# Splitting the second plus-point product around the first group statistics, and reordering the ScalarE start-up sequence for images 1 and 2

A Trainium2 kernel in raw Bass, reviewed for correctness before it was run.

## The reference

~~~python
import numpy as np
import jax
import jax.numpy as jnp
def _softmax(x, axis=-1):
    return jax.nn.softmax(x, axis=axis)
def _gelu(x):
    return jax.nn.gelu(x, approximate=True)
def _silu(x):
    return jax.nn.silu(x)
def _sigmoid(x):
    return jax.nn.sigmoid(x)
def _layernorm(x, axis=-1, eps=1e-05):
    m = jnp.mean(x, axis=axis, keepdims=True)
    v = jnp.var(x, axis=axis, keepdims=True)
    return (x - m) / jnp.sqrt(v + eps)
def _scatter_add(tgt, idx, src, axis=0):
    return tgt.at[idx].add(src)
def _segment_sum(src, seg, n):
    return jax.ops.segment_sum(src, seg, n)
kernel_name = 'mk_conv_preact_d2_conv_nchw256_r2_5adcac'
def setup_inputs(seed: int=0):
    np.random.seed(seed)
    _w = jnp.asarray
    def _rec_inputs():
        import jax
        import jax.numpy as jnp
        _gk = jax.random.key(seed)
        x = -0.0003929 + 0.9999 * jax.random.normal(jax.random.fold_in(_gk, 1), (16, 128, 32, 32), jnp.float32)
        return x
    x = _rec_inputs()
    def _L0_conv_setup():
        import jax, jax.numpy as jnp
        import numpy as np
        from jax import lax
        BN_EPS = 1e-05
        key = jax.random.key(seed)
        ks = jax.random.split(key, 4)
        B, C1, H, W = (16, 128, 32, 32)
        E, C2, K = (4, 128, 3)
        x = jax.random.normal(ks[0], (B, C1, H, W), dtype=jnp.float32)
        w_route = jax.random.normal(ks[1], (E, C1), dtype=jnp.float32) * 0.02
        b_route = jnp.zeros((E,), dtype=jnp.float32)
        w_experts = jax.random.normal(ks[2], (E, C2, C1, K, K), dtype=jnp.float32) * 0.02
        bn_gamma = jnp.ones((C2,), dtype=jnp.float32)
        bn_beta = jnp.zeros((C2,), dtype=jnp.float32)
        bn_mean = jnp.zeros((C2,), dtype=jnp.float32)
        bn_var = jnp.ones((C2,), dtype=jnp.float32)
        return {'x': x, 'w_route': w_route, 'b_route': b_route, 'w_experts': w_experts, 'bn_gamma': bn_gamma, 'bn_beta': bn_beta, 'bn_mean': bn_mean, 'bn_var': bn_var}
    _L0_conv_all = _L0_conv_setup()
    _L0_conv_in = {k: v for k, v in _L0_conv_all.items() if k in ('w_route', 'b_route', 'w_experts', 'bn_gamma', 'bn_beta', 'bn_mean', 'bn_var')}
    del _L0_conv_all
    def _L1_conv_setup():
        import jax, jax.numpy as jnp
        import numpy as np
        key = jax.random.key(seed)
        kx, kw = jax.random.split(key)
        x = jax.random.normal(kx, (32, 128, 56, 56), dtype=jnp.float32)
        W = jax.random.normal(kw, (128, 128, 3, 3), dtype=jnp.float32)
        return {'x': x, 'W': W}
    _L1_conv_all = _L1_conv_setup()
    _L1_conv_in = {k: v for k, v in _L1_conv_all.items() if k in ('W',)}
    del _L1_conv_all
    return {'x': x, 'L0_conv_w_route': _L0_conv_in['w_route'], 'L0_conv_b_route': _L0_conv_in['b_route'], 'L0_conv_w_experts': _L0_conv_in['w_experts'], 'L0_conv_bn_gamma': _L0_conv_in['bn_gamma'], 'L0_conv_bn_beta': _L0_conv_in['bn_beta'], 'L0_conv_bn_mean': _L0_conv_in['bn_mean'], 'L0_conv_bn_var': _L0_conv_in['bn_var'], 'L1_conv_W': _L1_conv_in['W']}
def reference(x, L0_conv_w_route, L0_conv_b_route, L0_conv_w_experts, L0_conv_bn_gamma, L0_conv_bn_beta, L0_conv_bn_mean, L0_conv_bn_var, L1_conv_W):
    import jax
    import jax.numpy as jnp
    def _L0_conv_ref(x, w_route, b_route, w_experts, bn_gamma, bn_beta, bn_mean, bn_var):
        import jax, jax.numpy as jnp
        import numpy as np
        from jax import lax
        BN_EPS = 1e-05
        pooled = jnp.mean(x, axis=(2, 3))
        routing = jax.nn.sigmoid(pooled @ w_route.T + b_route)
        E, Co, Ci, kh, kw = w_experts.shape
        w = w_experts.reshape(E * Co, Ci, kh, kw)
        pad = kh // 2
        y = lax.conv_general_dilated(x, w, window_strides=(1, 1), padding=[(pad, pad), (pad, pad)], dimension_numbers=('NCHW', 'OIHW', 'NCHW'))
        B, _, Ho, Wo = y.shape
        y = y.reshape(B, E, Co, Ho, Wo)
        out = jnp.einsum('beohw,be->bohw', y, routing)
        inv = bn_gamma / jnp.sqrt(bn_var + BN_EPS)
        out = out * inv[None, :, None, None] + (bn_beta - bn_mean * inv)[None, :, None, None]
        return jax.nn.silu(out)
    def _L1_conv_ref(x, W):
        import jax, jax.numpy as jnp
        import numpy as np
        Wb = jnp.sign(W)
        out = jax.lax.conv_general_dilated(x, Wb, window_strides=(1, 1), padding=((1, 1), (1, 1)), rhs_dilation=(1, 1), dimension_numbers=('NCHW', 'OIHW', 'NCHW'), feature_group_count=1)
        return out
    def _gn(v, G=32, eps=1e-05):
        B_, C_, H_, W_ = v.shape
        g = v.reshape(B_, G, C_ // G, H_, W_)
        m = jnp.mean(g, axis=(2, 3, 4), keepdims=True)
        s = jnp.var(g, axis=(2, 3, 4), keepdims=True)
        return ((g - m) / jnp.sqrt(s + eps)).reshape(v.shape)
    def _ln_c(v, eps=1e-06):
        m = jnp.mean(v, axis=1, keepdims=True)
        s = jnp.var(v, axis=1, keepdims=True)
        return (v - m) / jnp.sqrt(s + eps)
    def _ln_t(v, eps=1e-05):
        m = jnp.mean(v, axis=-1, keepdims=True)
        s = jnp.var(v, axis=-1, keepdims=True)
        return (v - m) / jnp.sqrt(s + eps)
    def _to_tokens(v):
        B_, C_, H_, W_ = v.shape
        return v.reshape(B_, C_, H_ * W_).transpose(0, 2, 1)
    def _from_tokens(t, like):
        B_, C_, H_, W_ = like.shape
        return t.transpose(0, 2, 1).reshape(B_, C_, H_, W_)
    x = x + _L0_conv_ref(_gn(x), L0_conv_w_route, L0_conv_b_route, L0_conv_w_experts, L0_conv_bn_gamma, L0_conv_bn_beta, L0_conv_bn_mean, L0_conv_bn_var)
    x = x + _L1_conv_ref(_gn(x), L1_conv_W)
    return x
_drawn_inputs = setup_inputs
def setup_inputs(seed=0):
    import zlib
    import numpy as np
    out = dict(_drawn_inputs(seed))
    spreads = {'L0_conv_b_route': (0.0, 0.381),
     'L0_conv_bn_gamma': (1.0, 0.2),
     'L0_conv_bn_beta': (0.0, 0.1),
     'L0_conv_bn_mean': (0.0, 0.1),
     'L0_conv_bn_var': (1.0, 0.2)}
    factors = {'L0_conv_w_route': 52.774}
    for name, (base, spread) in spreads.items():
        noise = np.random.default_rng([zlib.crc32(name.encode()), seed]).standard_normal(out[name].shape)
        drawn = base * np.exp(spread * noise) if base else spread * noise
        out[name] = jnp.asarray(drawn.astype(out[name].dtype))
    for name, factor in factors.items():
        out[name] = (out[name] * factor).astype(out[name].dtype)
    return out
~~~

## The kernel before

This version passed the check below.

Parts that the change does not touch are left out, as marked.

~~~python
from contextlib import ExitStack
import numpy as np
import concourse.bass as bass
from concourse import mybir
F32 = mybir.dt.float32
F16 = mybir.dt.float16
I32 = mybir.dt.int32
ALU = mybir.AluOpType
ACT = mybir.ActivationFunctionType
B, C, H, W = 16, 128, 32, 32
E, K = 4, 3
HW = H * W
GSIZE = 4
PH = H + 2
KCO = K * C
BANK = 512
GN_EPS = 1e-5
BN_EPS = 1e-5
ACT_SCALE = 256.0
TILES, TROWS = H // 4, 4
POINTS = 6
M1, M2, P1, P2, P0, PINF = range(POINTS)
INVERSE_SCALE = -1.0 / 6.0
K_ZERO, K_INF = -1.5, -6.0
P1_SUM = 6.0
G0, G2, G1 = 0, 1, 2
KX_ORDER = (1, 0, 2)
KX_PLACE = {kx: n for n, kx in enumerate(KX_ORDER)}
DIRECT_PARTS = ((G1, 0, 1), (G1, 1, 3), (G0, 0, 3), (G2, 0, 3))
SLOT_ROW = {G0: 0, G1: 1, G2: 2}
TAP_ORDER = (4, 3, 5, 1, 0, 2, 7, 6, 8)
MID, IN = 0, 1
LAG = 3
CHAINS = B + LAG
LATE = 1
LAST_TILES = 6
LAST_ROWS = LAST_TILES * TROWS
LAST_REST = H - LAST_ROWS + 1
LAST_SCALE = 64.0
RING = 3
QUARTERS = 4
WARM = (40, 8, 15, 26)
FIRST_MIX = tuple((p, x) for p in range(4) for x in (1, 2, 3))
P_GAMMA, P_BETA, P_MEAN, P_VAR, P_WROUTE, P_BROUTE, P_COLS = 0, 1, 2, 3, 4, 8, 12
def build(nc, x, w_experts, w_sign, params, out):
# ... lines 46 to 49 left out
    with ExitStack() as ctx:
        def sb(name, shape, dt=F32):
            return ctx.enter_context(nc.sbuf_tensor(name, shape, dt))
        def psum(name, shape):
            return ctx.enter_context(nc.psum_tensor(name, shape, F32))
        def sem(name):
            return ctx.enter_context(nc.semaphore(name))
        X = sb("X", [C, B, PH, W])
        we = sb("we", [C, K, K, E, C])
        U = [sb(f"U{p}", [C, K, KCO]) for p in range(RING)]
        UM = [sb(f"UM{p}", [C, 4, KCO]) for p in range(2)]
# ... lines 61 to 64 left out
        V = [sb(f"V{p}", [C, TILES, POINTS, W]) for p in range(2)]
# ... lines 66 to 126 left out
        pb = psum("pb", [C, TILES, 2, W])
        pa = psum("pa", [C, TILES, 2, W])
        pe_ = psum("pe_", [C, TILES, 2, W])
        pc = psum("pc", [C, 2, BANK])
# ... lines 131 to 220 left out
        ND = 1
        DVE_RESIDUAL = (0, B - 1)
# ... lines 223 to 248 left out
        def nine(u):
            return u[:].rearrange("p g (k n) -> p (g k) n", k=K)
        def tap_weights(row, kx):
            return row[:, KX_PLACE[kx] * C:(KX_PLACE[kx] + 1) * C]
        def direct_bank(i):
            return (pc, pd)[i + 2 - ND]
# ... lines 255 to 272 left out
        def logits(c):
            return flat3(pa[:])[:, 0:E] if c == 0 else small_bank(c)[:, 128 + E * c:128 + E * (c + 1)]
        def dma_added_before(i):
            return sum(1 for j in range(i % 2, i, 2) if j not in DVE_RESIDUAL)
# ... lines 277 to 335 left out
        def _(pool):
# ... lines 337 to 350 left out
                g.dma_start(out_v[i, :, :], ev[i % 2][:], accum_op=ALU.add).then_inc(out_added[i % 2], 16)
            g.memset(nhalf[:], -0.5).then_inc(zeroed, 1)
            g.memset(ones16[:], 1.0).then_inc(zeroed, 1)
            g.memset(ones[:], 1.0).then_inc(zeroed, 1)
            g.memset(epsilon[:, 0:1], GN_EPS / ACT_SCALE ** 2).then_inc(zeroed, 1)
            g.iota(gdist[:], [[GSIZE, C // GSIZE], [0, GSIZE]], base=0, channel_multiplier=-1) \
             .then_inc(gdist_ready, 1)
            g.memset(xn[:, 0:PH:PH - 1, :], 0.0).then_inc(zeroed, 1)
            g.memset(epsilon[:, 1:2], GN_EPS / LAST_SCALE ** 2).then_inc(zeroed, 1)
            pool.wait_ge(gmat_ready, 1)
            g.iota(gdist[:], [[1, C]], base=0, channel_multiplier=-1).then_inc(gdist_ready, 1)
            pool.wait_ge(zeroed, 1)
            pool.wait_ge(bn_ve_ready, 1)
            g.tensor_tensor(bn_rs[:], bn_ve[:], nhalf[:, 0:1], ALU.pow).then_inc(bn_rs_ready, 1)
            for c in range(LAG):
                power(c)
            for t in range(ND):
                if t not in DVE_RESIDUAL:
                    residual(t)
            for t in range(1, B + 1):
                power(t + LAG - 1)
                if 0 <= t - 2 < B - LATE:
                    add_output(t - 2)
                if ND <= t < B and t not in DVE_RESIDUAL:
                    residual(t)
        @block.tensor
        def _(pe):
            mm_ = nc.tensor.matmul
            def warm(products):
                for n in range(products):
                    mm_(pd[:, 0, 0:C], ones16[:], ones16[:], start=True, stop=True)
            def first_group_mean():
                pe.wait_ge(agg_ready, 1)
                mm_(gnm(0, IN), gneg[:], agg[0][:, 0:1], start=True, stop=True).then_inc(gnm_ready, 1)
            def wait_bank(c):
                if c > 2:
                    wait(pe, nbias_mid_ready, c - LAG)
                    pe.wait_ge(nbias_in_ready, 1)
                    pe.wait_ge(centre_ready, 2 * (min(c, B) - 1))
                    pe.wait_ge(dev_ready, min(c, B) - 1)
                    pe.wait_ge(th_ready, min(c, B))
            def group_mean(c):
                k = cols(c)[0]
                if k == IN:
                    pe.wait_ge(nm_in_ready, c + 1)
                else:
                    pe.wait_ge(nm_mid_ready, c - LAG + 1)
                wait_bank(c)
                mm_(gnm(c, k), gmat[:], nm(c, k), start=True, stop=True).then_inc(gnm_ready, 1)
            def group_var(c):
                k = cols(c)[0]
                if c == 0:
                    pe.wait_ge(first_spread_ready, 1)
                else:
                    pe.wait_ge(spread_ready, columns_to(c))
                    if c < LAG:
                        pe.wait_ge(centre_ready, 2 * c)
                data = first_spread_col[:] if c == 0 else spread(c, k)
                mm_(gvar(c, k), gmat[:], data, start=True, stop=True).then_inc(gvar_ready, 1)
            def group_stats(c):
                if c < B:
                    pe.wait_ge(nm_in_ready, c + 1)
                pe.wait_ge(nm_mid_ready, c - LAG + 1)
                pe.wait_ge(spread_ready, columns_to(c))
                wait_bank(c)
                step = 1 if c < B else 3
                mm_(gstats(c, 0, 4, step), gmat[:], stats[:, c, 0:4:step], start=True, stop=True).then_inc(gvar_ready, 1)
            def route_logits(i):
                pe.wait_ge(pooled_ready, i + 1)
                mm_(logits(i), ones[:], pooled[:, i, :], start=True, stop=True).then_inc(logits_ready, 1)
            def direct_part(i, part, half, some=slice(None)):
                slot, a, b = DIRECT_PARTS[part]
                taps = KX_ORDER[a:b]
                ky = SLOT_ROW[slot]
                last = part == len(DIRECT_PARTS) - 1
                if half == 0:
                    pe.wait_ge(xn_top_ready, 1)
                else:
                    pe.wait_ge(xn_ready, 1)
                pe.wait_ge(mixed, mixed_to(part, E - 1))
                r0, r1 = reach(ky, half * (H // 2), (half + 1) * (H // 2), H)
                rows = direct_bank(i)[:, half, :].rearrange("p (h w) -> p h w", w=W)
                for kx in taps[some]:
                    c0, c1 = reach(kx, 0, W, W)
                    mm = mm_(rows[:, r0 - half * (H // 2):r1 - half * (H // 2), c0:c1],
                             tap_weights(U[i % RING][:, slot, :], kx),
                             xn[:, r0 + ky:r1 + ky, c0 + kx - 1:c1 + kx - 1],
                             start=(part == 0), stop=(last and kx == taps[-1]))
                if last and kx == taps[-1]:
                    mm.then_inc(direct_ready, 1)
            def point(t, bank, j, k, weights):
                for n, kx in enumerate(KX_ORDER):
                    c0, c1 = reach(kx, 0, W, W)
                    mm = mm_(bank[:, :, j, c0:c1], tap_weights(weights, kx),
                             V[t % 2][:, :, k, c0 + kx - 1:c1 + kx - 1], start=(n == 0), stop=(n == K - 1))
                return mm
            def minus_points(t):
                r = rank(t)
                pe.wait_ge(v_ready, 5 * r + 2)
                wait(pe, minus_ready, r)
                for j, k in enumerate((M1, M2)):
                    pe.wait_ge(kernel_ready, 4 * r + k + 1)
                    mm = point(t, pb, j, k, UM[t % 2][:, k, :])
                mm.then_inc(m_ready, 1)
            def plus_point(t, j):
                r = rank(t)
                k = (P1, P2)[j]
                pe.wait_ge(v_ready, 5 * r + 4)
                wait(pe, sums_ready, 2 * r)
                pe.wait_ge(kernel_ready, 4 * r + k + 1)
                mm = point(t, pa, j, k, UM[t % 2][:, k, :])
                if j == 1:
                    mm.then_inc(m_ready, 1)
            def end_points(t):
                r = rank(t)
                pe.wait_ge(v_ready, 5 * r + 5)
                wait(pe, y_ready, 4 * r)
                for j, (k, slot) in enumerate(((P0, G0), (PINF, G2))):
                    mm = point(t, pe_, j, k, U[t % RING][:, slot, :])
                mm.then_inc(m_ready, 1)
            def product(i, part, tap, first, last):
                ky, kx = tap // K, tap % K
                r0, r1 = reach(ky, first // W, last // W, H)
                c0, c1 = reach(kx, 0, W, W)
                rows = pc[:, first // BANK, 0:last - first].rearrange("p (h w) -> p h w", w=W)
                mm = mm_(rows[:, r0 - first // W:r1 - first // W, c0:c1], ws[:, tap * C:(tap + 1) * C],
                         plane((hi, lo)[part], i)[:, r0 + ky - 1:r1 + ky - 1, c0 + kx - 1:c1 + kx - 1],
                         start=(part == 0 and tap == TAP_ORDER[0]), stop=(part == 1 and tap == TAP_ORDER[-1]))
                if part == 1 and tap == TAP_ORDER[-1]:
                    mm.then_inc(conv_ready, 1)
            def sign_half(i, part, half, taps=TAP_ORDER):
                if part == 0:
                    pe.wait_ge(hi_ready, 1 if i == half == 0 else his(i))
                    if half == 0:
                        wait(pe, evacuated, min(i, B - LATE))
                else:
                    pe.wait_ge(lo_ready, i + 1)
                for tap in taps:
                    product(i, part, tap, half * BANK, (half + 1) * BANK)
            def last_pair(part, n):
                r = rank(B)
                bank, points = ((pb, (M1, M2)), (pa, (P1, P2)), (pe_, (P0, PINF)))[n]
                if part == 0:
                    pe.wait_ge(last_hi_ready, n + 1)
                    if n == 0:
                        pe.wait_ge(sign_points_ready, 4)
                        pe.wait_ge(minus_ready, r)
                    elif n == 1:
                        pe.wait_ge(sums_ready, 2 * r)
                    else:
                        pe.wait_ge(y_ready, 4 * r + 2)
                else:
                    pe.wait_ge(last_lo_ready, n + 1)
                for j, k in enumerate(points):
                    weights = ws[:, (k - P0) * 2 * KCO:((k - P0) * 2 + 1) * KCO] if k >= P0 else wpoint[:, k, :]
                    for m, kx in enumerate(KX_ORDER):
                        c0, c1 = reach(kx, 0, W, W)
                        mm = mm_(bank[:, 0:LAST_TILES, j, c0:c1], weights[:, kx * C:(kx + 1) * C],
                                 last_points((hi, lo)[part])[:, :, k, c0 + kx - 1:c1 + kx - 1],
                                 start=(part == j == m == 0), stop=(part == j == 1 and m == K - 1))
                if part == 1:
                    mm.then_inc(last_m_ready, 1)
            def last_residual():
                pe.wait_ge(silu_ready, 1)
                pe.wait_ge(eye_ready, 1)
                pe.wait_ge(h_ready, h_before(B - 1) + 2)
                mm_(pd[:, 0, 0:(H - LAST_ROWS) * W], eye[:], img(B - 1)[:, LAST_ROWS * W:HW], start=True, stop=False)
            def last_direct(part):
                (pe.wait_ge(last_hi_ready, 4) if part == 0 else pe.wait_ge(last_lo_ready, 4))
                rows = pd[:, 0, 0:(H - LAST_ROWS) * W].rearrange("p (h w) -> p h w", w=W)
                for tap in TAP_ORDER:
                    ky, kx = tap // K, tap % K
                    r0, r1 = reach(ky, LAST_ROWS, H, H)
                    c0, c1 = reach(kx, 0, W, W)
                    first = r0 + ky - 1 - (LAST_ROWS - 1)
                    mm = mm_(rows[:, r0 - LAST_ROWS:r1 - LAST_ROWS, c0:c1], ws[:, tap * C:(tap + 1) * C],
                             last_rest((hi, lo)[part])[:, first:first + r1 - r0, c0 + kx - 1:c1 + kx - 1],
                             start=False, stop=(part == 1 and tap == TAP_ORDER[-1]))
                if part == 1:
                    mm.then_inc(last_m_ready, 1)
            def sign_conv_last():
                for n in range(2):
                    last_pair(0, n)
                    last_pair(1, n)
                last_direct(0)
                last_direct(1)
                last_pair(0, 2)
                last_pair(1, 2)
            pe.wait_ge(zeroed, 2)
            warm(WARM[0])
            pe.wait_ge(zeroed, 3)
            pe.wait_ge(gmat_ready, 2)
            first_group_mean()
            warm(WARM[1])
            group_var(0)
            warm(WARM[2])
            route_logits(0)
            warm(WARM[3])
            direct_part(0, 0, 0)
            direct_part(0, 0, 1)
            direct_part(0, 1, 0, slice(0, 1))
            group_mean(1)
            direct_part(0, 1, 0, slice(1, 2))
            group_var(1)
            direct_part(0, 1, 1)
            direct_part(0, 2, 0, slice(0, 1))
            route_logits(1)
            group_mean(2)
            direct_part(0, 2, 0, slice(1, 3))
            direct_part(0, 2, 1, slice(0, 1))
            group_var(2)
            direct_part(0, 2, 1, slice(1, 3))
            direct_part(0, 3, 0, slice(0, 2))
            route_logits(2)
            direct_part(0, 3, 0, slice(2, 3))
            direct_part(0, 3, 1)
            for t in range(1, B + 1):
                c = t + LAG - 1
                if t < B:
                    minus_points(t)
                    if t > 1:
                        group_stats(c)
                        sign_half(t - 2, 1, 1, TAP_ORDER[-1:])
                    plus_point(t, 0)
                    if t == 1:
                        group_stats(c)
                    plus_point(t, 1)
                    end_points(t)
                if t == 1:
                    pe.wait_ge(ws_ready, 1)
                if t == B:
                    sign_conv_last()
                elif t == B - 1:
                    sign_half(t - 1, 0, 0)
                    sign_half(t - 1, 0, 1, TAP_ORDER[:5])
                    group_mean(c + 1)
                    sign_half(t - 1, 0, 1, TAP_ORDER[5:])
                    sign_half(t - 1, 1, 0, TAP_ORDER[:5])
                    last_residual()
                    group_var(c + 1)
                    sign_half(t - 1, 1, 0, TAP_ORDER[5:])
                    sign_half(t - 1, 1, 1)
                else:
                    sign_half(t - 1, 0, 0)
                    sign_half(t - 1, 0, 1)
                    if c < B:
                        route_logits(c)
                    sign_half(t - 1, 1, 0)
                    sign_half(t - 1, 1, 1, TAP_ORDER[:-1])
        @block.scalar
        def _(act):
            activation = nc.scalar.activation
            def mean_in(i):
                act.wait_ge(x_loaded[i], 16)
                wait(act, nm_in_ready, i)
                activation(junk["mean"][:], img(i), ACT.Identity, scale=-1.0 / HW,
                           accum_out=nm(i, IN)).then_inc(nm_in_ready, 1)
            def var_in(i):
                act.wait_ge(nm_in_ready, i + 1)
                wait(act, var_in_ready, i)
                activation(junk["var"][:], img(i), ACT.Square, bias=nm(i, IN),
                           accum_out=var[:, i, IN:IN + 1]).then_inc(var_in_ready, 1)
            def mean_mid(i):
                c = i + LAG
                act.wait_ge(silu_ready, silus(i))
                activation(nm(c, MID), ysum[:, i:i + 1], ACT.Identity, bias=nm(i, IN),
                           scale=-1.0 / HW).then_inc(nm_mid_ready, 1)
            def var_mid(i):
                c = i + LAG
                wait_h(act, i)
                act.wait_ge(nm_mid_ready, i + 1)
                wait(act, var_mid_ready, i)
                activation(junk["mid"][:], img(i), ACT.Square, bias=nm(c, MID),
                           accum_out=var[:, c, MID:MID + 1]).then_inc(var_mid_ready, 1)
            def last_mean():
                i, c = B - 1, CHAINS - 1
                act.wait_ge(silu_ready, silus(i) - 1)
                activation(last_nm[:], ysum[:, i:i + 1], ACT.Identity, bias=nm(i, IN),
                           scale=-1.0 / HW).then_inc(last_nm_ready, 1)
                act.wait_ge(silu_ready, silus(i))
                act.wait_ge(last_nm_ready, 1)
                activation(nm(c, MID), last_ysum[:], ACT.Identity, bias=last_nm[:, 0:1],
                           scale=-1.0 / HW).then_inc(nm_mid_ready, 1)
            def last_variance():
                i, c = B - 1, CHAINS - 1
                act.wait_ge(nm_mid_ready, i + 1)
                for half in range(2):
                    act.wait_ge(h_ready, h_before(i) + half + 1)
                    wait(act, var_mid_ready, i + half)
                    activation(junk["mid"][:, 0:BANK], img(i)[:, half * BANK:(half + 1) * BANK], ACT.Square,
                               bias=nm(c, MID),
                               accum_out=(var[:, c, MID:MID + 1], last_var[:])[half]).then_inc(var_mid_ready, 1)
                    if half == 0:
                        squares(c)
                        act.wait_ge(dev2_ready, c)
                        act.wait_ge(var_mid_ready, i + 1)
                        activation(last_spread[:], dev2[:, c, MID:MID + 1], ACT.Identity, bias=var[:, c, MID:MID + 1],
                                   scale=float(HW)).then_inc(last_spread_ready, 1)
                act.wait_ge(last_spread_ready, 1)
                act.wait_ge(var_mid_ready, i + 2)
                activation(spread(c, MID), last_spread[:], ACT.Identity,
                           bias=last_var[:, 0:1]).then_inc(spread_ready, 1)
            def squares(c):
                a, b = cols(c)
                if not in_one(c):
                    act.wait_ge(gnm_ready, gnm_chain(c))
                if c == CHAINS - 1:
                    act.wait_ge(last_gm_ready, 1)
                if b > IN:
                    act.wait_ge(nm_in_ready, c + 1)
                if a == MID:
                    act.wait_ge(nm_mid_ready, c - LAG + 1)
                if in_one(c):
                    act.wait_ge(base_ready, 1)
                    activation(dev2[:, c, a:b], stats[:, c, a:b], ACT.Square, bias=base[:, 0:1]).then_inc(dev2_ready, 1)
                else:
                    activation(dev2[:, c, a:b], gnm(c, a), ACT.Square, bias=nm(c, a),
# ... lines 668 to 676 left out
            def deviation(c):
                if c < B:
                    act.wait_ge(nm_in_ready, c + 1)
                    activation(dev[:, c:c + 1], gnm(c, IN), ACT.Identity, bias=nm(c, IN), scale=-1.0) \
                        .then_inc(dev_ready, 1)
            def deviations(c):
                squares(c)
                deviation(c)
                add_variance(c, IN)
            def variance(c):
                k = cols(c)[0]
                last = c == CHAINS - 1
# ... lines 689 to 712 left out
            def centring(i):
                if in_one(i):
                    act.wait_ge(gvar_ready, i + 1)
                else:
                    act.wait_ge(gnm_ready, gnm_chain(i))
                for n, factor in enumerate((1.0, P1_SUM)):
                    activation(centre[:, i, n:n + 1], gnm(i, IN), ACT.Copy, scale=-factor).then_inc(centre_ready, 1)
            def pads(i):
# ... lines 721 to 741 left out
                    act.wait_ge(m_ready, 3 * (rank(i - RING) + 1))
                elif i - RING >= 0:
                    act.wait_ge(direct_ready, 2 * (i - RING + 1))
                for part in range(len(DIRECT_PARTS)):
                    act.wait_ge(we_loaded[part], 16)
                activation(nine(U[i % RING]), expert(0), ACT.Copy,
                           scale=route[:, i, 0:1]).then_inc(mix_first, 1)
            def mix_first_part(i, part):
                act.wait_ge(route_ready, i + 1)
                act.wait_ge(we_loaded[part], 16)
                activation(kernel_part(U[i % RING], part), expert_part(0, part), ACT.Copy,
                           scale=route[:, i, 0:1]).then_inc(mix_first, 1)
            def sign_weights():
                act.wait_ge(ws_loaded, 16)
                activation(ws[:], ws_raw[:], ACT.Sign).then_inc(ws_ready, 1)
            def copy_minus(t):
                r = rank(t)
                act.wait_ge(m_ready, 3 * r + 1)
                wait(act, sums_ready, 2 * r)
                activation(minus[:], flat3(pb[:]), ACT.Copy).then_inc(minus_ready, 1)
            def silu(i):
                if i == 0:
                    act.wait_ge(bn_ready, 5)
                if i < ND:
                    act.wait_ge(direct_ready, 2 * (i + 1))
                    activation(flat3(y[i % 2][:]), flat(direct_bank(i)[:]), ACT.Silu, bias=bn_shift[:, 0:1],
                               scale=bn_direct[:, 0:1], accum_out=ysum[:, i:i + 1]).then_inc(silu_ready, 1)
                elif i < B - 1:
                    act.wait_ge(y_ready, 4 * (rank(i) + 1))
                    activation(flat3(y[i % 2][:]), flat3(y[i % 2][:]), ACT.Silu, bias=bn_shift[:, 0:1],
                               scale=bn_tiles[:, 0:1], accum_out=ysum[:, i:i + 1]).then_inc(silu_ready, 1)
                else:
                    for half in range(2):
                        act.wait_ge(y_ready, 4 * rank(i) + 4 + 2 * half)
                        part = flat3(y[i % 2][:, half * (TILES // 2):(half + 1) * (TILES // 2), :, :])
                        activation(part, part, ACT.Silu, bias=bn_shift[:, 0:1], scale=bn_tiles[:, 0:1],
                                   accum_out=(ysum[:, i:i + 1], last_ysum[:])[half]).then_inc(silu_ready, 1)
            def split_hi(i):
                c = i + LAG
                act.wait_ge(nbias_mid_ready, i + 1)
                if i >= 2:
                    act.wait_ge(conv_ready, 2 * (i - 1))
                for first, last in ((0, H // 2 + 1), (H // 2 + 1, H)) if i == 0 else ((0, H),):
                    activation(plane(hi, i)[:, first:last, :], img(i).rearrange("p (h w) -> p h w", h=H)[:, first:last, :],
                               ACT.Identity, bias=nbias[:, c, MID:MID + 1], scale=rstd[:, c, MID:MID + 1]) \
                        .then_inc(hi_ready, 1)
            def split_hn(i):
                c = i + LAG
                wait(act, lo_ready, i)
                activation(hn[:], img(i), ACT.Identity, bias=nbias[:, c, MID:MID + 1],
                           scale=rstd[:, c, MID:MID + 1]).then_inc(hn_ready, 1)
            def last_hi():
                c = CHAINS - 1
                act.wait_ge(rstd_ready, c + 1)
                act.wait_ge(conv_ready, 2 * (B - 2))
                for n, k in enumerate((M1, P1, P0)):
                    act.wait_ge(last_v_ready, (2, 4, 5)[n])
                    activation(last_points(hi)[:, :, k:k + 2, :], V[0][:, 0:LAST_TILES, k:k + 2, :], ACT.Copy,
                               scale=rstd[:, c, MID:MID + 1]).then_inc(last_hi_ready, 1)
                activation(last_rest(hi), xn[:, LAST_ROWS:H + 1, :], ACT.Copy,
                           scale=rstd[:, c, MID:MID + 1]).then_inc(last_hi_ready, 1)
            def last_copy_minus():
                act.wait_ge(last_m_ready, 1)
                act.wait_ge(sums_ready, 2 * rank(B))
                activation(minus[:, 0:LAST_TILES * 2 * W], flat3(pb[:])[:, 0:LAST_TILES * 2 * W],
                           ACT.Copy).then_inc(last_minus_ready, 1)
            def last_direct_out():
                act.wait_ge(last_m_ready, 3)
                activation(last_out, pd[:, 0, 0:(H - LAST_ROWS) * W], ACT.Copy,
                           scale=1.0 / LAST_SCALE).then_inc(last_out_ready, 1)
                act.wait_ge(last_out_ready, 1)
                act.dma_start(out_v[B - 1, :, LAST_ROWS * W:HW], last_out).then_inc(stored, 16)
            def evacuate(i):
                act.wait_ge(conv_ready, 2 * (i + 1))
                if i >= 2:
                    act.wait_ge(out_added[i % 2], 16 * (i // 2))
                activation(ev[i % 2][:], flat(pc[:]), ACT.Copy, scale=1.0 / ACT_SCALE).then_inc(evacuated, 1)
            for q in (1, 3):
                act.dma_start(quarter(q), x_quarters[0, q, :, :]).then_inc(x_quarter_loaded[q], 16)
            act.wait_ge(zeroed, 1)
            activation(warm_out[:], nhalf[:, 0:1], ACT.Silu)
            act.wait_ge(zeroed, 6)
            bias(0, IN)
            routing(0)
            mix_first_part(0, 0)
            normalise_rows(0, H // 2 + 1, H)
            mix_first_part(0, 1)
            mean_in(1)
            mix_first_part(0, 2)
            var_in(1)
            mix_first_part(0, 3)
            deviations(1)
            centring(1)
            pads(1)
            variance(1)
            mean_in(2)
            pooled_plane(1)
            var_in(2)
            routing(1)
            mix(1)
            deviations(2)
            centring(2)
            pads(2)
            variance(2)
            mean_in(3)
            pooled_plane(2)
            var_in(3)
            routing(2)
            mix(2)
            sign_weights()
            silu(0)
            mean_mid(0)
            squares(LAG)
            add_variance(LAG, IN)
            var_mid(0)
            add_variance(LAG, MID)
            copy_minus(1)
            for t in range(1, B):
                c = t + LAG - 1
                if t > 1:
                    var_mid(t - 1)
                    add_variance(c, MID)
                variances(c)
                if t > 1:
                    copy_minus(t)
                    evacuate(t - 2)
                deviation(c)
                if c < B:
                    centring(c)
                    pads(c)
                bias(c, MID)
                split_hi(t - 1)
                if c < B:
                    pooled_plane(c)
                split_hn(t - 1)
                if t == 1:
                    silu(t)
                    mean_mid(t)
                if t > 1:
                    silu(t)
                if 1 < t < B - 1:
                    mean_mid(t)
                if c + 1 < B:
                    mean_in(c + 1)
                if c + 1 < B:
                    var_in(c + 1)
                if c + 1 < CHAINS - 1:
                    squares(c + 1)
                if c + 1 < B:
                    add_variance(c + 1, IN)
                if c < B:
                    routing(c)
                    mix(c)
            last_mean()
            last_variance()
            variance(CHAINS - 1)
            last_hi()
            evacuate(B - 2)
            last_copy_minus()
            last_direct_out()
        @block.vector
        def _(dve):
            v = nc.vector
            def group_matrix():
                dve.wait_ge(gdist_ready, 1)
                v.tensor_scalar(gge[:], gdist[:], -float(GSIZE - 1), 1.0 / GSIZE, ALU.is_ge, ALU.mult) \
                 .then_inc(gge_ready, 1)
                dve.wait_ge(gge_ready, 1)
                v.scalar_tensor_tensor(out=gmat[:], in0=gdist[:], scalar=0.0, in1=gge[:], op0=ALU.is_le,
                                       op1=ALU.mult).then_inc(gmat_ready, 1)
                dve.wait_ge(gmat_ready, 1)
                v.tensor_scalar(gneg[:], gmat[:], -1.0, None, ALU.mult).then_inc(gmat_ready, 1)
            def parameters():
                dve.wait_ge(prm_loaded, 16)
                v.tensor_scalar(bn_ve[:], prm[:, P_VAR:P_VAR + 1], BN_EPS, None, ALU.add).then_inc(bn_ve_ready, 1)
                v.tensor_scalar(bshare[:], prm[:, P_BROUTE:P_BROUTE + E], 1.0 / C, None, ALU.mult) \
                 .then_inc(route_prm_ready, 1)
                v.tensor_scalar(wroute[:], prm[:, P_WROUTE:P_WROUTE + E], -1.0 / ACT_SCALE, None, ALU.mult) \
                 .then_inc(route_prm_ready, 1)
            def bn_factor():
                dve.wait_ge(bn_rs_ready, 1)
                v.tensor_tensor(bn_full[:], bn_rs[:], prm[:, P_GAMMA:P_GAMMA + 1], ALU.mult).then_inc(bn_ready, 1)
            def bn_scales():
                dve.wait_ge(bn_ready, 1)
                v.tensor_tensor(bn_mscale[:], bn_full[:], prm[:, P_MEAN:P_MEAN + 1], ALU.mult).then_inc(bn_ready, 1)
                v.tensor_scalar(bn_direct[:], bn_full[:], 1.0 / ACT_SCALE, None, ALU.mult).then_inc(bn_ready, 1)
                v.tensor_scalar(bn_tiles[:], bn_full[:], 0.5 * INVERSE_SCALE / ACT_SCALE, None, ALU.mult) \
                 .then_inc(bn_ready, 1)
            def bn_offset():
                dve.wait_ge(bn_ready, 2)
                v.tensor_tensor(bn_shift[:], prm[:, P_BETA:P_BETA + 1], bn_mscale[:], ALU.subtract) \
                 .then_inc(bn_ready, 1)
            def part_stats(i, n):
                size = HW // parts[i].shape[1]
# ... lines 936 to 1002 left out
            def kernel_rows(i, sign):
                if i < ND or i >= B:
                    return
                u, um, r = U[i % RING], UM[i % 2], rank(i)
                first = M1 if sign < 0 else P1
                dve.wait_ge(even_ready, 2 * r + 1)
# ... lines 1009 to 1052 left out
            def inverse_sums(t):
                r = rank(t)
                dve.wait_ge(minus_ready, r + 1)
                dve.wait_ge(m_ready, 3 * r + 2)
                v.tensor_tensor(flat3(sums[:]), flat3(pa[:]), minus[:], ALU.add).then_inc(sums_ready, 1)
                v.tensor_tensor(flat3(diffs[:]), flat3(pa[:]), minus[:], ALU.subtract).then_inc(sums_ready, 1)
            def inverse_inner(t):
                r, yt = rank(t), y[t % 2]
# ... lines 1061 to 1143 left out
            def last_low_parts():
                c = CHAINS - 1
                dve.wait_ge(rstd_ready, c + 1)
                dve.wait_ge(sign_points_ready, 4)
                for n, k in enumerate((M1, P1, P0)):
                    dve.wait_ge(last_hi_ready, n + 1)
                    dve.wait_ge(last_v_ready, (2, 4, 5)[n])
# ... lines 1151 to 1157 left out
            def last_inverse():
                n, scale = LAST_TILES * 2 * W, INVERSE_SCALE / LAST_SCALE
                dve.wait_ge(last_minus_ready, 1)
                dve.wait_ge(last_m_ready, 2)
                v.tensor_tensor(flat3(sums[:])[:, 0:n], flat3(pa[:])[:, 0:n], minus[:, 0:n], ALU.add) \
                 .then_inc(last_sums_ready, 1)
                v.tensor_tensor(flat3(diffs[:])[:, 0:n], flat3(pa[:])[:, 0:n], minus[:, 0:n], ALU.subtract) \
                 .then_inc(last_sums_ready, 1)
                sm, df, yt = sums[:, 0:LAST_TILES], diffs[:, 0:LAST_TILES], y[0][:, 0:LAST_TILES]
# ... lines 1167 to 1253 left out
def kernel(x, L0_conv_w_route, L0_conv_b_route, L0_conv_w_experts, L0_conv_bn_gamma, L0_conv_bn_beta,
# ... lines 1255 to 1260 left out
    arrays = {
        "x": lay(x),
        "w_experts": lay(np.transpose(np.asarray(L0_conv_w_experts), (2, 3, 4, 0, 1))[:, :, list(KX_ORDER)]),
        "w_sign": lay(np.transpose(np.asarray(L1_conv_W), (1, 2, 3, 0))),
        "params": lay(np.concatenate(params, axis=1)),
    }
    nc = bacc.Bacc("TRN2", target_bir_lowering=False, num_devices=1)
    args = [nc.dram_tensor(n, a.shape, mybir.dt.from_np(a.dtype), kind="ExternalInput").ap() for n, a in arrays.items()]
    out = nc.dram_tensor("out", (B, C, H, W), F32, kind="ExternalOutput").ap()
# ... lines 1270 to 1273 left out
~~~

## The change

The change tightens the start-up of the pipelined Winograd convolution. On TensorE, the P2 product is issued in two pieces, so its first tap runs ahead of `group_stats(3)` and fills the wait for those statistics. On ScalarE, the deviation step of chain 1 and the variance steps of chains 1 and 2 move ahead of less urgent work (`mix_first_part(0, 3)`, `centring(1)`, `pads`), so that GpSimd can start the reciprocal roots earlier. The arithmetic is meant to stay the same.

~~~diff
--- before.py
+++ after.py
@@ -437,13 +437,14 @@
                              xn[:, r0 + ky:r1 + ky, c0 + kx - 1:c1 + kx - 1],
                              start=(part == 0), stop=(last and kx == taps[-1]))
                 if last and kx == taps[-1]:
                     mm.then_inc(direct_ready, 1)
-            def point(t, bank, j, k, weights):
-                for n, kx in enumerate(KX_ORDER):
+            def point(t, bank, j, k, weights, taps=KX_ORDER):
+                for kx in taps:
                     c0, c1 = reach(kx, 0, W, W)
                     mm = mm_(bank[:, :, j, c0:c1], tap_weights(weights, kx),
-                             V[t % 2][:, :, k, c0 + kx - 1:c1 + kx - 1], start=(n == 0), stop=(n == K - 1))
+                             V[t % 2][:, :, k, c0 + kx - 1:c1 + kx - 1], start=(kx == KX_ORDER[0]),
+                             stop=(kx == KX_ORDER[-1]))
                 return mm
             def minus_points(t):
                 r = rank(t)
                 pe.wait_ge(v_ready, 5 * r + 2)
@@ -451,16 +452,16 @@
                 for j, k in enumerate((M1, M2)):
                     pe.wait_ge(kernel_ready, 4 * r + k + 1)
                     mm = point(t, pb, j, k, UM[t % 2][:, k, :])
                 mm.then_inc(m_ready, 1)
-            def plus_point(t, j):
+            def plus_point(t, j, taps=KX_ORDER):
                 r = rank(t)
                 k = (P1, P2)[j]
                 pe.wait_ge(v_ready, 5 * r + 4)
                 wait(pe, sums_ready, 2 * r)
                 pe.wait_ge(kernel_ready, 4 * r + k + 1)
-                mm = point(t, pa, j, k, UM[t % 2][:, k, :])
-                if j == 1:
+                mm = point(t, pa, j, k, UM[t % 2][:, k, :], taps)
+                if j == 1 and taps[-1] == KX_ORDER[-1]:
                     mm.then_inc(m_ready, 1)
             def end_points(t):
                 r = rank(t)
                 pe.wait_ge(v_ready, 5 * r + 5)
@@ -571,11 +572,12 @@
                     if t > 1:
                         group_stats(c)
                         sign_half(t - 2, 1, 1, TAP_ORDER[-1:])
                     plus_point(t, 0)
+                    plus_point(t, 1, KX_ORDER[:1])
                     if t == 1:
                         group_stats(c)
-                    plus_point(t, 1)
+                    plus_point(t, 1, KX_ORDER[1:])
                     end_points(t)
                 if t == 1:
                     pe.wait_ge(ws_ready, 1)
                 if t == B:
@@ -828,22 +830,22 @@
             mix_first_part(0, 1)
             mean_in(1)
             mix_first_part(0, 2)
             var_in(1)
+            deviations(1)
             mix_first_part(0, 3)
-            deviations(1)
+            variance(1)
             centring(1)
             pads(1)
-            variance(1)
             mean_in(2)
             pooled_plane(1)
             var_in(2)
             routing(1)
             mix(1)
             deviations(2)
             centring(2)
+            variance(2)
             pads(2)
-            variance(2)
             mean_in(3)
             pooled_plane(2)
             var_in(3)
             routing(2)
~~~

## The check

The check is the build for the chip, then a run in the instruction-level simulator with its race detector on. The run must end, and the outputs must be finite and agree with the reference within bounds. The ways it can end:

A. it passes
B. a data race: two accesses to the same memory (SBUF, PSUM or DRAM) that nothing orders, a PSUM bank conflict among them
C. a semaphore race: a wait that different increments can meet, or an increment or clear that is not ordered with a wait and can change what the wait sees
D. deadlock or hang: instructions wait on each other for ever, whether the build finds the cycle, the simulator stops, or the run times out
E. NaN or inf turns up in an output or on the way
F. wrong values: finite, but they differ from the reference by more than the check allows
G. a read of memory that was never written or still holds another tile's data, or an access out of bounds
H. the build refuses the kernel: no space, an operand or instruction that the hardware rules do not allow, or a check of the builder such as low-precision accumulation
I. the chip stops the program with an error

## The review, before the run

**ScalarE start-up, chain 1 (highest risk).** The new order is `var_in(1)`, `deviations(1)`, `mix_first_part(0, 3)`, `variance(1)`, `centring(1)`, `pads(1)`. Each step needs its producers traced.

- `deviations(1)` needs `gnm_ready` from `group_mean(1)`. TensorE reaches that after `direct_part(0, 1, 0, slice(0, 1))`, which needs the mix of parts 0 and 1 only. ScalarE has already issued parts 0, 1 and 2, so moving part 3 later closes no cycle here.
- `add_variance(1, IN)`, inside `deviations(1)`, supplies `spread_ready` for `group_var(1)`.
- The body of `variance(1)` is not shown. Its role is still clear: it follows `group_var` everywhere, selects something by `last = c == CHAINS - 1` (there are two epsilon columns), and feeds `power(c)` on GpSimd, which cannot read PSUM. It therefore consumes `gvar(1, IN)` and must wait for `gvar_ready >= 2`. `group_var(0)` gives the first increment and `group_var(1)` the second.
- `group_var(1)` is unchanged. Besides `spread_ready` it has `if c < LAG: pe.wait_ge(centre_ready, 2 * c)`, so with c = 1 it waits for `centre_ready >= 2`.

**Who raises `centre_ready`.** Only `centring(i)` does in the code shown, twice per call, and its first call on ScalarE is `centring(1)`. The bank guard confirms that chain 0 contributes nothing. `wait_bank(c)` asks for `2 * (min(c, B) - 1)`, which is 4 at c = 3, exactly the sum of `centring(1)` and `centring(2)`. The neighbouring `dev_ready` wait of `min(c, B) - 1` counts from chain 1 in the same way. So `centre_ready` is 0 until `centring(1)` runs.

This closes a cycle. ScalarE stands in `variance(1)` waiting for `gvar_ready` 2. TensorE stands in `group_var(1)` waiting for `centre_ready` 2. The two increments sit in `centring(1)`, which is now behind `variance(1)` in ScalarE's in-order stream. Before the change `centring(1)` came first, so the wait was met.

The TensorE wait has a purpose. `centring` reads `gnm(i, IN)` from PSUM while `group_var` writes `gvar`, apparently in the same small bank. The Trainium skill's PSUM page says that such accesses from two engines collide per bank and quadrant.

**Chain 2.** The order is `deviations(2)`, `centring(2)`, `variance(2)`, `pads(2)`. `group_var(2)` needs `centre_ready >= 4`, and `centring(2)` still precedes `variance(2)`. This one is sound.

**Split of `plus_point`.**

- Flags: `KX_ORDER = (1, 0, 2)`. The piece `KX_ORDER[:1]` holds kx = 1 and gets `start`. The piece `KX_ORDER[1:]` ends at kx = 2 and gets `stop`. This matches the former n-based flags, and default calls are unchanged.
- Counts: `m_ready` rises only when `j == 1 and taps[-1] == KX_ORDER[-1]`, so once per t. The first piece ends at kx = 1 and adds nothing. The total stays three per Winograd image.
- Accumulation: `pa` is 8·2·32 = 512 fp32, one bank. The `start` of j = 1 clears bits after j = 0 has finished. `group_stats(3)` lands between the pieces, but `pa` is wholly occupied by points at that time, and the old order already put these statistics between j = 0 and j = 1. They must lie in another bank.
- Waits: the first piece asks for `kernel_ready >= 4` before `group_stats(3)`. P1 and P2 appear to come from one `kernel_rows(1, +)` call, so nothing there should need those statistics. This is the second doubtful place, and it lies later in the run than the cycle above.

**Numerics, shapes and reads.** Operands and tap order are unchanged, there are no new buffers, and the moved ScalarE steps use the same slices.

Least trust: `variance(1)` ahead of `centring(1)`, against the `centre_ready` wait in `group_var`.

Chances: A 3%, B 2%, C 1%, D 92%, E 0.5%, F 0.5%, G 0.5%, H 0.3%, I 0.2%.

Forecast: D.

## The result

The version deadlocked.

~~~text
DeadlockException: Deadlock detected!
simulate(): machine quiescent with 17 timeline(s) still parked — deadlock:
  core 0 I-139: parked on SemWait { wait: SyncWait { sync_type: semaphore, id: 150, ant_name: Some("ve_ready"), wait_mode: sem_ge_imm, wait_value: Some(1), wait_reg: None }, receive_overhead_ns: 35 }
  core 0 I-141: parked on DeviceAcquire { device: Engine { engine: Pool, component: WAIT_STAGE }, role: OTHER, parts: DeviceParts { mask: 65535, mode: 0 } }
  core 0 I-143: parked on DeviceAcquire { device: Engine { engine: Pool, component: WAIT_STAGE }, role: OTHER, parts: DeviceParts { mask: 65535, mode: 0 } }
  core 0 I-145: parked on DeviceAcquire { device: Engine { engine: Pool, component: WAIT_STAGE }, role: OTHER, parts: DeviceParts { mask: 65535, mode: 0 } }
  core 0 I-1803: parked on SemWait { wait: SyncWait { sync_type: semaphore, id: 149, ant_name: Some("gvar_ready"), wait_mode: sem_ge_imm, wait_value: Some(2), wait_reg: None }, receive_overhead_ns: 8 }
  core 0 I-1805: parked on DeviceAcquire { device: Engine { engine: Activation, component: WAIT_STAGE }, role: OTHER, parts: DeviceParts { mask: 65535, mode: 0 } }
  core 0 I-1806: parked on DeviceAcquire { device: Engine { engine: Activation, component: WAIT_STAGE }, role: OTHER, parts: DeviceParts { mask: 65535, mode: 0 } }
  core 0 I-1808: parked on DeviceAcquire { device: Engine { engine: Activation, component: WAIT_STAGE }, role: OTHER, parts: DeviceParts { mask: 65535, mode: 0 } }
  core 0 I-1810: parked on DeviceAcquire { device: Engine { engine: Activation, component: WAIT_STAGE }, role: OTHER, parts: DeviceParts { mask: 65535, mode: 0 } }
  core 0 I-2896: parked on SemWait { wait: SyncWait { sync_type: semaphore, id: 154, ant_name: Some("zr_ready"), wait_mode: sem_ge_imm, wait_value: Some(1), wait_reg: None }, receive_overhead_ns: 7 }
  core 0 I-2898: parked on DeviceAcquire { device: Engine { engine: DVE, component: WAIT_STAGE }, role: OTHER, parts: DeviceParts { mask: 65535, mode: 0 } }
  core 0 I-363: parked on DeviceAcquire { device: Engine { engine: PE, component: WAIT_STAGE }, role: OTHER, parts: DeviceParts { mask: 65535, mode: 0 } }
  core 0 I-363: parked on SemWait { wait: SyncWait { sync_type: semaphore, id: 164, ant_name: Some("centre_ready"), wait_mode: sem_ge_imm, wait_value: Some(2), wait_reg: None }, receive_overhead_ns: 29 }
  core 0 I-365: parked on DeviceAcquire { device: Engine { engine: PE, component: WAIT_STAGE }, role: OTHER, parts: DeviceParts { mask: 65535, mode: 0 } }
[cut]
~~~

## The repair

A later version passed the same check. Against the failing version:

~~~diff
--- before.py
+++ after.py
@@ -826,21 +826,21 @@
             bias(0, IN)
             routing(0)
             mix_first_part(0, 0)
             normalise_rows(0, H // 2 + 1, H)
             mix_first_part(0, 1)
             mean_in(1)
             mix_first_part(0, 2)
             var_in(1)
             deviations(1)
+            centring(1)
             mix_first_part(0, 3)
             variance(1)
-            centring(1)
             pads(1)
             mean_in(2)
             pooled_plane(1)
             var_in(2)
             routing(1)
             mix(1)
             deviations(2)
             centring(2)
             variance(2)
~~~

## Why

The fault is the new order on ScalarE, set against a wait on TensorE that the change leaves alone.

TensorE, in code order:

- `group_mean(1)` raises `gnm_ready`.
- `group_var(1)` waits for `spread_ready`, then runs `pe.wait_ge(centre_ready, 2 * c)`, because 1 < `LAG`. With c = 1 that asks for 2.
- Only after that does its product raise `gvar_ready` for the second time. The first increment comes from `group_var(0)`, whose branch has no `centre_ready` wait.

ScalarE, in the failing order:

- `deviations(1)`
- `mix_first_part(0, 3)`
- `variance(1)`
- `centring(1)`

`centring(1)` raises `centre_ready` twice, once per factor. No earlier call of `centring` stands in the ScalarE stream.

TensorE therefore stops in `group_var(1)`, whose product would raise `gvar_ready` to 2. ScalarE stops before `centring(1)`, which would raise `centre_ready` to 2. Each engine waits for an increment that lies behind the other's wait.

The tool shows both ends. I-363 is parked on `centre_ready`, `wait_value: Some(2)`, with I-363 and I-365 also listed at the PE wait stage. I-1803 is parked on `gvar_ready`, `wait_value: Some(2)`, with the Activation wait stage filled behind it.

The body of `variance` is left out, but the `gvar_ready` wait can be placed by elimination.

- `mix_first_part` shows only waits on `route_ready` and `we_loaded`.
- `deviations(1)` cannot hold the wait. It precedes `centring(1)` in the version that passed, which would then have hung.
- `centring(1)` has a branch that waits for `gvar_ready` at `i + 1`, which is also 2. That branch cannot be the one taken for i = 1, because both passing versions would then hang against the `centre_ready` wait.

That leaves `variance(1)`.

The repair moves `centring(1)` directly behind `deviations(1)`, ahead of `variance(1)`. `centring(1)` then needs only the group mean, which TensorE delivers before `group_var(1)`. `centre_ready` reaches 2, the product runs, `gvar_ready` reaches 2 and `variance(1)` proceeds. This is a cure: no wait is dropped or weakened, and the edge that opened the cycle is restored.

The repair also puts `mix_first_part(0, 3)` behind `centring(1)`. That is not what breaks the cycle, since the version before the change had part 3 ahead of `centring(1)` and passed. Moving `centring(1)` only to just before `variance(1)` should therefore do as well (not run).

The split of `plus_point`, the `taps` argument of `point`, and the chain 2 order have nothing to do with the fault. The repair leaves all three as they are in the failing version, and the repaired version passed. In chain 2, `centring(2)` still precedes `variance(2)`, so `centre_ready` reaches the 4 that `group_var(2)` needs.

Two things are not settled. GpSimd is parked on `ve_ready` and VectorE on `zr_ready`, and the producers of both are left out. They fit engines starved by the cycle, but the printed code does not prove it. The layout of `small_bank` is also left out, so it stays open whether the `centre_ready` wait protects a PSUM bank that `gnm` and `gvar` share.

## On a chip

Yes, it would hang on a chip: the waits are real semaphore waits in fixed instruction order, and neither engine can reach the increment that the other needs. The Trainium skill's page on debugging hangs lists an unsatisfiable set of semaphore waits as a cause of kernel hangs, and by the same page the runtime would report the stalled execute as `NRT_TIMEOUT` or as status 1204. This rests on that page and the code; no chip run is shown.

## The review in hindsight

The review named the cycle and the letter. The deciding step was to ask who raises `centre_ready` rather than only what `variance(1)` reads: "`centre_ready` is 0 until `centring(1)` runs". It checked that claim with numbers, through `2 * (min(c, B) - 1)` in `wait_bank`, which gives 4 at c = 3, just what `centring(1)` and `centring(2)` add up to; a `wait_ge` alone does not rule out further increments, but the printed ScalarE stream has no `centring(0)`.

It also inferred from the role of `variance` that the hidden body waits for `gvar_ready` 2, and I-1803 shows that value.

One gap is real but harmless. `centring` has an `in_one(i)` branch that itself waits on `gvar_ready`, and the review passed over it. If that branch applied to i = 1, the cycle would exist in either order. The earlier version's pass excludes this, and the review could have said so before any run.

The doubt it raised about the early first piece of `plus_point` was ranked below the cycle, and the repaired version keeps that piece and passes.

## What to carry to other kernels

When steps of an in-order engine stream are reordered, list for each moved step the semaphores it raises as well as those it waits for, and find every wait on other engines that needs the step. A step can be what lets an instruction on another engine run even where that instruction does not take the step's output as an operand, as `centring(1)` did through the `centre_ready` wait in `group_var(1)`. Check each trip separately: here the chain 2 reorder kept the needed order and the chain 1 reorder did not.
